# A change to a kernel

A Trainium2 kernel in raw Bass. Each change is traced through the code before it is run; then its result is given, and at the end why.

## The inputs

From the reference program:

~~~python
kernel_name = 'mk_prb_d2_jaxref_r8_5363b2'
~~~

The reference program's inputs, by name, type and shape:

~~~text
L0_attn_x: float32 [4, 512, 256]
L0_attn_Wq: float32 [2048, 256]
L0_attn_Wkv: float32 [256, 256]
L0_attn_Wkvh: float32 [32, 256]
L0_attn_Wg: float32 [32, 256]
L0_attn_Wout: float32 [256, 2048]
L0_ffn_gate: float32 [256, 32]
L0_ffn_gate_up_proj: float32 [32, 256, 192]
L0_ffn_down_proj: float32 [32, 96, 256]
L1_attn_Wq: float32 [256, 256]
L1_attn_bq: float32 [256]
L1_attn_Wk: float32 [256, 64]
L1_attn_bk: float32 [64]
L1_attn_Wv: float32 [256, 64]
L1_attn_bv: float32 [64]
L1_attn_Wo: float32 [64, 256]
L1_attn_bo: float32 [256]
L1_ffn_norm_w: float32 [256]
L1_ffn_gate_w: float32 [32, 256]
L1_ffn_w13: float32 [32, 256, 256]
L1_ffn_w2: float32 [32, 128, 256]
L1_ffn_shared_gate_w: float32 [256, 128]
L1_ffn_shared_up_w: float32 [256, 128]
L1_ffn_shared_down_w: float32 [128, 256]
~~~

## The kernel

This version passes the check below. Parts that the changes do not touch are left out, as marked.

~~~python
from contextlib import ExitStack, contextmanager
import numpy as np
import concourse.bass as bass
import concourse.mybir as mybir
F32 = mybir.dt.float32
F32R = mybir.dt.float32r
BF16 = mybir.dt.bfloat16
I32 = mybir.dt.int32
U32 = mybir.dt.uint32
ALU = mybir.AluOpType
ACT = mybir.ActivationFunctionType
AX = mybir.AxisListType
P = 128
BATCH, SEQ, EMB = 4, 512, 256
TOKENS = BATCH * SEQ
TILES = TOKENS // P
ROWS = SEQ // P
KC = EMB // P
EXPERTS, TOPK = 32, 4
SLOT_TILES = 96
SLOTS = SLOT_TILES * P
USED_TILES = (TOKENS * TOPK + EXPERTS * (P - 1)) // P
UNROLL = 4
STEPS = 8
EARLY_TILES = 6
CAP1 = 2 * TOKENS * TOPK // EXPERTS
OUT_OF_RANGE = 1 << 16
XW = EMB + 2 * TOPK
EXPERT_AT, DEST_AT = EMB, EMB + TOPK
TRASH = UNROLL * P
PLACES = 8
ZEROS = 16
ZERO_W = SLOT_TILES * XW // ZEROS
LAST_ROW_TILE = CAP1 // P - 1
H0, D0, I0 = 16, 128, 96
H1, D1, I1 = 4, 16, 128
HP1 = 32
GROUPS1 = 4
MASKED = -1e30
PARTS_AT, W_PARTS_AT = 1024, 2 * KC * SEQ
PARTS_W = W_PARTS_AT + 2 * 2 * KC * P
PV0, PKH0, PG0, PGATE0 = 0, D0, D0 + 2 * H0, D0 + 4 * H0
PROJ0 = PGATE0 + EXPERTS
_CONST = dict(ident=P, before=P, upto=P, ones=P, mask=P, iota=EXPERTS, index=1, trash=UNROLL,
              cos0=SEQ, sin0=SEQ)
def const_at(name):
    at = 0
    for n, w in _CONST.items():
        if n == name:
            return at, at + w
        at += w
    raise KeyError(name)
CONST_W = sum(_CONST.values())
class Buffers:
    pass
def make_buffers(nc, ctx):
    s = Buffers()
    def sb(name, shape, dt=F32):
        t = ctx.enter_context(nc.sbuf_tensor(name, shape, dt))
        return t
    s.const = sb("const", [P, CONST_W])
    s.identb = sb("identb", [P, P], BF16)
    s.maskb = sb("maskb", [P, P], BF16)
    s.beforeb = sb("beforeb", [P, P], BF16)
    s.onesb = sb("onesb", [P, P], BF16)
    s.x = sb("x_res", [P, TILES, EMB])
    s.xn = sb("xn", [P, TILES, XW])
    xnT_at = nc.sbuf_base
    s.xnT = sb("xnT", [P, KC, TOKENS])
    s.xlow = nc.alloc_sbuf_tensor_at("xlow", [P, KC, TOKENS], F32R, offset=xnT_at)
    big_a_at = nc.sbuf_base
    s.big_a = sb("big_a", [P, 80 * 256])
    s.parts = nc.alloc_sbuf_tensor_at("parts", [P, PARTS_W], F32R, offset=big_a_at + 4 * PARTS_AT)
    s.parts1 = nc.alloc_sbuf_tensor_at("parts1", [P, 8 * SEQ], F32R, offset=big_a_at + 4 * 2 * SEQ)
    s.big_b = sb("big_b", [P, 32 * 256])
    probs_at = nc.sbuf_base
    s.probs = sb("probs", [P, 2, 1280])
    s.shift = nc.alloc_sbuf_tensor_at("shift", [P, 2, SEQ], F32R, offset=probs_at)
    s.onesr = nc.alloc_sbuf_tensor_at("onesr", [P, P], F32R, offset=probs_at + 4 * 2 * SEQ)
    s.probsT = sb("probsT", [P, 1280])
    s.qT = sb("qT", [P, 2, SEQ])
    s.kT = sb("kT", [P, 2, SEQ])
    s.wq = sb("wq", [P, 2, KC, P])
    s.work = sb("work", [P, 4 * SEQ])
    s.rope, s.khb = (s.work[:, 2 * SEQ * i:2 * SEQ * (i + 1)].rearrange("p (a n) -> p a n", a=2) for i in range(2))
    s.rope_a, s.rope_b = s.rope[:, 0], s.rope[:, 1]
    s.kh = sb("kh", [P, TILES, 2 * H0])
    s.weight = sb("weight", [P, TILES, TOPK])
    s.slot_w = sb("slot_w", [P, TOPK, TILES], I32)
    s.slot_r = sb("slot_r", [P, TOPK, TILES], I32)
    s.tile_expert = sb("tile_expert", [1, SLOT_TILES], I32)
    s.tile_tag = sb("tile_tag", [P, SLOT_TILES])
    s.place = sb("place", [P, PLACES], I32)
    s.place_f = sb("place_f", [P, UNROLL])
    s.last_tile = sb("last_tile", [P, 1], I32)
    s.logits = sb("logits", [P, TILES, EXPERTS])
    s.negmax = sb("negmax", [P, 2, ROWS])
    s.psumrow = sb("sumrow", [P, 2, ROWS])
    s.rsum = sb("rsum", [P, 2, ROWS])
    s.stats = sb("stats", [P, TILES, 6])
    s.meanvar = sb("meanvar", [P, TILES, 2])
    s.rstd = sb("rstd", [P, TILES])
    s.ps = [ctx.enter_context(nc.psum_tensor(f"bank{i}", [P, 512], F32)) for i in range(8)]
    def const(name):
        a, b = const_at(name)
        return s.const[:, a:b]
    s.c = const
    s.gu0 = s.big_a[:, 0:KC * EXPERTS * 2 * I0].rearrange("p (k n) -> p k n", k=KC)
    s.oT = [s.big_a[:, at * 256:(at + 32) * 256].rearrange("p (h n) -> p h n", h=H0) for at in (16, 48)]
    s.dn0 = s.big_a[0:I0, 48 * 256:80 * 256]
    s.wout = s.big_b[:, 0:16 * 256].rearrange("p (h n) -> p h n", h=H0)
    s.kpT = s.big_b[:, 16 * 256:24 * 256]
    s.vp = s.big_b[:, 24 * 256:32 * 256].rearrange("p (t n) -> p t n", t=TILES)
    s.gu1 = s.big_a[:, 0:KC * EXPERTS * 2 * I1].rearrange("p (k n) -> p k n", k=KC)
    s.dn1 = s.big_b[:, :]
    s.stacks = s.xlow[:].rearrange("p k (u n) -> p (k u) n", n=2 * SEQ)
    s.gath = [s.big_a[:, at:at + UNROLL * EMB].rearrange("p (j e) -> p j e", j=UNROLL) for at in (0, 64 * 256)]
# ... lines 118 to 121 left out
    def sem(name):
        made.append(nc.alloc_semaphore(name=f"{name}_{tag}"))
        return made[-1]
# ... lines 125 to 129 left out
        self.eng, self.sem, self.n = eng, sem, 0
# ... lines 131 to 134 left out
def norm_block0(nc, s, d, xs_zeroed):
    wcat = s.big_a[:, 0:KC * PROJ0].rearrange("p (k n) -> p k n", k=KC)
    wk = key_weights(s)
    zeros = s.big_a[:, 48 * 256:48 * 256 + ZERO_W]
    kg = s.big_a[:, 4096:4096 + TILES * 4 * H0].rearrange("p (t n) -> p t n", t=TILES)
    with signals(nc, "n0") as sem, ExitStack() as ctx:
        const_in, x_in, w_in, dest_in, zero_made = map(sem, ("const_in", "x_in0", "w_in0", "dest_in", "zero_made"))
# ... lines 142 to 147 left out
        def _(sp):
# ... lines 149 to 159 left out
            sp.wait_ge(zero_made, 1)
            xs = d["xs"].rearrange("(p r) e -> p (r e)", p=P)
            for c in range(ZEROS):
                sp.dma_start(xs[:, ZERO_W * c:ZERO_W * (c + 1)], zeros).then_inc(xs_zeroed, 16)
# ... lines 164 to 166 left out
        def _(pool):
            nc.gpsimd.memset(zeros, 0.0).then_inc(zero_made, 1)
# ... lines 169 to 195 left out
            nc.vector.tensor_copy(s.beforeb[:], s.c("before")).then_inc(cast, 1)
# ... lines 197 to 240 left out
def key_weights(s):
    return s.big_a[:, 56 * 256:56 * 256 + KC * P].rearrange("p (k n) -> p k n", k=KC)
# ... lines 243 to 252 left out
def attn1_view(s, name):
    at = TAIL1
    for n, w in _ATTN1.items():
        if n == name:
            return s.big_a[:, at:at + w]
# ... lines 258 to 261 left out
    at = 0
# ... lines 263 to 271 left out
    at = b % 2 * 4 * SEQ
    return [s.parts1[:, at + i * SEQ:at + (i + 1) * SEQ] for i in range(4)]
def route_block(nc, s, d, layer, xs_zeroed=None):
    n = TILES * EXPERTS
    at = ROUTE_AT
    def scratch(width=n):
        nonlocal at
        at += width
        return s.big_a[:, at - width:at]
# ... lines 281 to 284 left out
    onehot = [te(scratch()) for _ in range(TOPK)]
    picked = [te(scratch()) for _ in range(TOPK)]
# ... lines 287 to 290 left out
    slot_f, shifted_top = scratch(TOPK * TILES), tk(scratch(TOPK * TILES))
# ... lines 292 to 302 left out
    if layer == 0:
        ng = TILES * 2 * H0
        kg = s.big_a[:, PROJ_AT:PROJ_AT + TILES * 4 * H0].rearrange("p (t n) -> p t n", t=TILES)
        proj, gate = kg[:, :, 0:2 * H0], kg[:, :, 2 * H0:4 * H0]
        mag, logf, soft, cum = (te(s.big_a[:, GAIN_AT + i * ng:GAIN_AT + (i + 1) * ng]) for i in range(4))
        khT = s.probs[0:H0, :, :].rearrange("p a n -> p (a n)")[:, 0:TOKENS]
# ... lines 309 to 311 left out
    else:
        _, _, sg, su, sd = shared_weights(s)
        xfT = s.big_b[:, 0:KC * TOKENS].rearrange("p (k n) -> p k n", k=KC)
# ... lines 315 to 320 left out
        q_full, k_full = s.big_a[:, 0:SEQ], s.big_a[:, SEQ:2 * SEQ]
    with signals(nc, f"r{layer}") as sem, ExitStack() as ctx:
# ... lines 323 to 331 left out
        moved = [sem(f"moved{k}") for k in range(TOPK)]
# ... lines 333 to 364 left out
        def _(pool):
# ... lines 366 to 376 left out
            else:
# ... lines 378 to 391 left out
                for k in range(TOPK):
                    pool.wait_ge(moved[k], 16 * EARLY_TILES)
        @block.scalar
        def _(act):
# ... lines 396 to 399 left out
            if layer == 0:
# ... lines 401 to 412 left out
                for c in range(4):
                    act.wait_ge(kh_turned, c + 1)
                    a(khT[:, c * 512:(c + 1) * 512], s.ps[4 + c][0:H0, :], ACT.Copy, scale=D0 ** -0.5).then_inc(khT_ready, 1)
# ... lines 416 to 434 left out
        def _(pe):
# ... lines 436 to 448 left out
                nc.tensor.matmul(ENDS[:, :], ntile, s.c("before")[0:EXPERTS, 0:2 * EXPERTS],
                                 start=True, stop=True).then_inc(ends_done, 1)
# ... lines 451 to 455 left out
            def running_sum(step, tri):
# ... lines 457 to 460 left out
                for b in range(BATCH):
                    for j in range(1, ROWS):
                        w, at = 2 * H0, b * ROWS * 2 * H0
# ... lines 464 to 467 left out
            if layer == 0:
# ... lines 469 to 482 left out
                for c in range(4):
                    for i in range(4):
                        mm = nc.tensor.transpose(s.ps[4 + c][0:H0, i * P:(i + 1) * P], s.kh[:, 4 * c + i, 0:H0], s.c("ident"))
# ... lines 486 to 533 left out
        def _(dve):
# ... lines 535 to 572 left out
            v.tensor_tensor(shifted_top, top[:, :, 0:TOPK], top[:, :, 0:1].to_broadcast([P, TILES, TOPK]),
                            ALU.subtract).then_inc(top_ready, 1)
            link(v.tensor_copy(argf, arg))
            for k in range(TOPK):
                ins = v.tensor_tensor(onehot[k], over_tiles(s.c("iota")), over_experts(argf[:, :, k]), ALU.is_equal)
                if k % 2:
                    link(ins)
                    ins = v.tensor_tensor(pair[k // 2], onehot[k - 1], onehot[k], ALU.add)
                    if k == TOPK - 1:
                        link(ins)
            v.tensor_tensor(many, pair[0], pair[1], ALU.add).then_inc(many_ready, 1)
            v.tensor_scalar(s.xn[:, :, EXPERT_AT:DEST_AT], argf[:, :, 0:TOPK], float(1 + EXPERTS * layer), None,
# ... lines 585 to 594 left out
            else:
                link(v.tensor_scalar(ntile_i, rows, float(CAP1), float(P - 1), ALU.min, ALU.add))
# ... lines 597 to 601 left out
            v.tensor_tensor(s.weight[:], shifted_top, rowsum.unsqueeze(2).to_broadcast([P, TILES, TOPK]), ALU.mult)
            if layer == 1:
                dve.wait_ge(ranked, 1)
                link(v.tensor_scalar(over, te(RANK[:, :]), float(CAP1), float(OUT_OF_RANGE), ALU.is_ge, ALU.mult))
# ... lines 606 to 613 left out
            else:
                link(v.scalar_tensor_tensor(out=rd, in0=te(RANK[:, :]), scalar=float(CAP1 - 1), in1=over_tiles(offset),
                                            op0=ALU.min, op1=ALU.add))
                link(v.tensor_tensor(rd, rd, over, ALU.add))
            for k in range(TOPK):
                ins = v.tensor_tensor(picked[k], onehot[k], rd, ALU.mult)
            link(ins)
            for k in range(TOPK):
                ins = v.tensor_reduce(slot_f[:, k * TILES:(k + 1) * TILES], picked[k], AX.X, ALU.add)
            link(ins)
            slots = slot_f.rearrange("p (k t) -> p k t", k=TOPK)
            if layer == 0:
                link(v.tensor_copy(s.slot_r[:], slots))
            else:
                v.tensor_copy(s.slot_w[:], slots).then_inc(slots_done, 1)
                kept = kept_weight(s)
                v.scalar_tensor_tensor(out=kept[:], in0=slot_f.rearrange("p (k t) -> p t k", k=TOPK),
                                       scalar=float(OUT_OF_RANGE), in1=s.weight[:], op0=ALU.is_lt, op1=ALU.mult)
            dve.wait_ge(row_done, 1)
            if layer == 1:
                offset_of = picked[0].rearrange("p t e -> p (t e)")[0:EXPERTS, 0:EXPERTS]
                v.scalar_tensor_tensor(out=offset_of, in0=ENDS[0:EXPERTS, 0:EXPERTS], scalar=0.0,
                                       in1=s.c("ident")[0:EXPERTS, 0:EXPERTS], op0=ALU.add, op1=ALU.mult,
                                       accum_out=s.place_f[0:EXPERTS, 0:1]).then_inc(place_found, 1)
                dve.wait_ge(place_found, 1)
                v.tensor_scalar(s.last_tile[0:EXPERTS, :], s.place_f[0:EXPERTS, 0:1], float(LAST_ROW_TILE),
                                float(USED_TILES - 1), ALU.add, ALU.min)
                link(v.tensor_scalar(s.tile_tag[:], TILE_ROW[:, :], float(1 + EXPERTS), None, ALU.add))
            v.tensor_copy(s.tile_expert[:], TILE_ROW[0:1, :]).then_inc(row_read, 1)
            if layer == 0:
                return
            for b in range(1, BATCH):
                hidden(b - 1)
                take(b)
                add_down(b - 1)
            hidden(BATCH - 1)
            add_down(BATCH - 1)
def kept_weight(s):
    return s.slot_r.bitcast(F32).rearrange("p k t -> p (k t)").rearrange("p (t k) -> p t k", k=TOPK)
def route_scratch(s, i):
    at = ROUTE_AT + i * TILES * EXPERTS
    return s.big_a[:, at:at + TILES * EXPERTS].rearrange("p (t e) -> p t e", t=TILES)
def scatter_tile(nc, s, d, layer, t, scattered, choices=range(TOPK)):
    slot = s.slot_r if layer == 0 else s.slot_w
    for k in choices:
        nc.gpsimd.indirect_dma_start(
            out=d["xs"], out_offset=bass.IndirectOffsetOnAxis(ap=slot[:, k, t:t + 1], axis=0),
            in_=s.xn[:, t, :], in_offset=None, bounds_check=SLOTS - 1, oob_is_err=False,
        ).then_inc(scattered[k], 16)
ROW_AT = [0, P, 3 * P, 6 * P]
COL_AT = [0, 4 * P, 7 * P, 9 * P]
SCORE_BANK = [(1, 384), (2, 0), (1, 0), (0, 0)]
ORDER = (3, 2, 0, 1)
BANK_FULL = {3: 1, 2: 3, 0: 3, 1: 4}
TURN_BANK = [(3, 0), (4, 0), (5, 0), (4, 384)]
ORDER0 = (1, 3, 2, 0)
SCORED0 = {1: 1, 3: 2, 2: 4, 0: 4}
MAXED0 = {1: 1, 3: 2, 2: 4, 0: 4}
FREED0 = {1: 1, 3: 2, 2: 4}
TURN_BANK0 = [(3, 0), (4, 0), (2, 256), (4, 384)]
TURN_ORDER = (0, 1, 3, 2)
TURNED0 = {0: 1, 1: 3, 3: 3, 2: 4}
QUERY_AFTER = {2: 0, 4: 1, 6: 2, 7: 3, 9: 4, 10: 5}
QUERY_TERMS = [(k, wp, xp) for k in range(KC) for wp, xp in ((0, 0), (0, 1), (1, 0))]
LAST_BANKS = (5, 3, 4, 0)
def attention_block0(nc, s, d, rows, extra):
    NU = len(rows) * H0
    combining = extra == "combine"
    x_high = [s.parts[:, i * KC * SEQ:(i + 1) * KC * SEQ].rearrange("p (k n) -> p k n", k=KC) for i in range(len(rows))]
    x_low = [s.xlow[:, :, b * SEQ:(b + 1) * SEQ] for b in rows]
    w_parts = [s.parts[:, W_PARTS_AT + i * 2 * KC * P:W_PARTS_AT + (i + 1) * 2 * KC * P].rearrange(
        "p (j k n) -> p j k n", j=2, k=KC) for i in range(2)]
    added = []
    for u in range(NU):
        if combining:
            added += [("row", u // 2, 2 * (u % 2)), ("row", u // 2, 2 * (u % 2) + 1)]
        if u >= H0 and u % 4 == 3:
            added.append(("out", u // H0 - 1, u % H0 // 4))
    added += [("out", len(rows) - 1, i) for i in range(ROWS)]
    added_at = {x: n + 1 for n, x in enumerate(added)}
    def tile_of(x):
        return x[1] if x[0] == "row" else rows[x[1]] * ROWS + x[2]
    def added_before(x):
        n = added_at[x] - 1
        return max([m + 1 for m in range(n) if tile_of(added[m]) == tile_of(x)], default=0)
    with signals(nc, f"a{rows[0]}") as sem, ExitStack() as ctx:
        xhigh, xlow, whigh, wlow = map(sem, ("xhigh", "xlow", "whigh", "wlow"))
        q_done, rope_part, q_ready, k_ready = map(sem, ("q_done", "rope_part", "q_ready", "k_ready"))
        scored, maxed, exped, rsum_ready, prob_ready = map(sem, ("scored", "maxed", "exped", "rsum", "prob"))
        turned, out_a, weighted, o_ready = map(sem, ("turned", "outa", "weighted", "o_ready"))
        wout_done, x_added = map(sem, ("wout_done", "x_added"))
        w_in = [sem(f"wq_in{i}") for i in range(2)]
        kh_in = [sem(f"kh_in{i}") for i in range(2)]
        gathered = [sem(f"gathered{i}") for i in range(UNROLL)]
        gu_in, stat, aggr = map(sem, ("gu_in", "stat", "aggr"))
        block = ctx.enter_context(nc.Block())
        @block.sync
        def _(sp):
            wq = d["wq0"].rearrange("(h k p) n -> p h k n", k=KC, p=P)
            for u in range(NU):
                bi, h, par = u // H0, u % H0, u % 2
                if u >= 2:
                    sp.wait_ge(wlow, u - 1)
                sp.dma_start(s.wq[:, par], wq[:, h]).then_inc(w_in[par], 16)
                if u >= 2:
                    sp.wait_ge(k_ready, u - 1)
                b = rows[bi]
                sp.dma_start(s.khb[:, par], d["khT"][h:h + 1, b * SEQ:(b + 1) * SEQ].to_broadcast([P, SEQ])
                             ).then_inc(kh_in[par], 16)
            if extra == "scatter":
                sp.wait_ge(q_done, NU)
                sp.wait_ge(wout_done, ROWS * (len(rows) - 1))
                sp.dma_start(s.gu0, d["gu0"].rearrange("(k p) n -> p k n", p=P)).then_inc(gu_in, 16)
                sp.wait_ge(gu_in, 16)
        @block.gpsimd
        def _(pool):
            def split_low(u):
                par = u % 2
                pool.wait_ge(whigh, u + 1)
                if u >= 2:
                    pool.wait_ge(q_done, u - 1)
                nc.gpsimd.tensor_tensor(w_parts[1][:, par], s.wq[:, par], w_parts[0][:, par].bitcast(F32),
                                        ALU.subtract).then_inc(wlow, 1)
            split_low(0)
            split_low(1)
            for u in range(NU):
                b, par = rows[u // H0], u % 2
                pool.wait_ge(kh_in[par], 16 * (u // 2 + 1))
                if u >= 2:
                    pool.wait_ge(scored, ROWS * (u - 1))
                nc.gpsimd.tensor_tensor(s.kT[:, par], s.kpT[:, b * SEQ:(b + 1) * SEQ], s.khb[:, par],
                                        ALU.mult).then_inc(k_ready, 1)
                if 1 <= u < NU - 1:
                    split_low(u + 1)
                pool.wait_ge(rope_part, u + 1)
                nc.gpsimd.tensor_tensor(s.qT[:, par], s.rope_a, s.rope_b, ALU.add).then_inc(q_ready, 1)
                t = u // 2
                for k in (2 * (u % 2), 2 * (u % 2) + 1):
                    if combining:
                        if t:
                            pool.wait_ge(x_added, added_at["row", t - 1, k])
                        nc.gpsimd.indirect_dma_start(
                            out=s.gath[0][:, k], out_offset=None, in_=d["ys"],
                            in_offset=bass.IndirectOffsetOnAxis(ap=s.slot_r[:, k, t:t + 1], axis=0),
                        ).then_inc(gathered[k], 16)
                    else:
                        scatter_tile(nc, s, d, 0, t, gathered, (k,))
            if not combining:
                for k in range(TOPK):
                    pool.wait_ge(gathered[k], 16 * TILES)
        @block.tensor
        def _(pe):
            def query_waits(u):
                pe.wait_ge(whigh, u + 1)
                pe.wait_ge(wlow, u + 1)
                pe.wait_ge(xhigh, u // H0 + 1)
                pe.wait_ge(xlow, u // H0 + 1)
                if u:
                    pe.wait_ge(rope_part, u)
            def query_term(u, n):
                k, wp, xp = QUERY_TERMS[n]
                bi, last = u // H0, n == len(QUERY_TERMS) - 1
                mm = nc.tensor.matmul(s.ps[6][:, :], w_parts[wp][:, u % 2, k, :], (x_high, x_low)[xp][bi][:, k, :],
                                      start=n == 0, stop=last)
                if last:
                    mm.then_inc(q_done, 1)
            def scores(u):
                par = u % 2
                pe.wait_ge(q_ready, u + 1)
                pe.wait_ge(k_ready, u + 1)
                for i in ORDER0:
                    if u and i in FREED0:
                        pe.wait_ge(exped, ROWS * (u - 1) + FREED0[i])
                    if u >= 2 and i == 1:
                        pe.wait_ge(out_a, ROWS * (u - 1))
                    bank, at = SCORE_BANK[i]
                    w = (i + 1) * P
                    nc.tensor.matmul(s.ps[bank][:, at:at + w], s.qT[:, par, i * P:(i + 1) * P], s.kT[:, par, 0:w],
                                     start=True, stop=False)
                    nc.tensor.matmul(s.ps[bank][:, at + w - P:at + w], s.identb[:], s.maskb[:],
                                     start=False, stop=True).then_inc(scored, 1)
            def turn_and_query(u, ahead):
                par, n = u % 2, 0
                pe.wait_ge(prob_ready, ROWS * u + ROWS)
                if u:
                    pe.wait_ge(out_a, ROWS * u)
                for j in TURN_ORDER:
                    bank, at = TURN_BANK0[j]
                    if j == 2 and u + 1 < NU:
                        pe.wait_ge(exped, ROWS * (u + 1) + 1)
                    for i in range(j, ROWS):
                        mm = nc.tensor.transpose(s.ps[bank][:, at + (i - j) * P:at + (i - j + 1) * P],
                                                 s.probs[:, par, ROW_AT[i] + j * P:ROW_AT[i] + (j + 1) * P], s.c("ident"))
                        if i == ROWS - 1:
                            mm.then_inc(turned, 1)
                        n += 1
                        if ahead < NU and n in QUERY_AFTER:
                            if QUERY_AFTER[n] == 0:
                                query_waits(ahead)
                            query_term(ahead, QUERY_AFTER[n])
            def values(u):
                if u:
                    pe.wait_ge(o_ready, u)
                for n, j in enumerate(TURN_ORDER):
                    w = (ROWS - j) * P
                    pe.wait_ge(out_a, ROWS * u + n + 1)
                    mm = nc.tensor.matmul(s.ps[7][:, j * P:], s.vp[:, rows[u // H0] * ROWS + j, :],
                                          s.probsT[:, COL_AT[j]:COL_AT[j] + w], start=n == 0, stop=n == ROWS - 1)
                mm.then_inc(weighted, 1)
            def project(bi, i, heads, bank):
                for h in heads:
                    mm = nc.tensor.matmul(s.ps[bank][:, 0:EMB], s.oT[bi][:, h, i * P:(i + 1) * P], s.wout[:, h, :],
                                          start=h == 0, stop=h == H0 - 1)
                if H0 - 1 in heads:
                    mm.then_inc(wout_done, 1)
            def project_quarter(u):
                bi, i, q = u // H0 - 1, u % H0 // 4, u % 4
                pe.wait_ge(o_ready, H0 * bi + 4 * q + 4)
# ... lines 832 to 840 left out
            for u in range(NU):
# ... lines 842 to 848 left out
                if u >= H0:
# ... lines 850 to 856 left out
            project(bi, 0, range(H0 - 1), LAST_BANKS[0])
# ... lines 858 to 860 left out
            for i in range(1, ROWS):
                project(bi, i, range(H0 - 1), LAST_BANKS[i])
                if i == 1:
                    pe.wait_ge(o_ready, NU)
                    project(bi, 0, (H0 - 1,), LAST_BANKS[0])
                project(bi, i, (H0 - 1,), LAST_BANKS[i])
        @block.vector
        def _(dve):
# ... lines 869 to 916 left out
            for u in range(NU):
# ... lines 918 to 927 left out
                if u >= H0 and u % 4 == 3:
                    add_out(u // H0 - 1, u % H0 // 4, 5)
# ... lines 930 to 945 left out
        def _(act):
# ... lines 947 to 966 left out
            def outs(u):
                bi, h = u // H0, u % H0
                if u:
                    act.wait_ge(weighted, u)
                for j in TURN_ORDER:
# ... lines 972 to 974 left out
                    nc.scalar.activation(s.probsT[:, COL_AT[j]:COL_AT[j] + w], s.ps[bank][:, at:at + w], ACT.Copy,
                                         scale=s.kh[:, rows[bi] * ROWS + j, H0 + h:H0 + h + 1]).then_inc(out_a, 1)
            def heads_out(u):
                act.wait_ge(weighted, u + 1)
                nc.scalar.activation(s.oT[u // H0][:, u % H0, :], s.ps[7][:, :], ACT.Copy).then_inc(o_ready, 1)
# ... lines 980 to 996 left out
def expert_block(nc, s, d, layer):
# ... lines 998 to 1008 left out
        at = UNROLL * XW
# ... lines 1010 to 1012 left out
    matched = s.wq[:].rearrange("p a k n -> p (a k n)")[:, 0:2 * TOPK].rearrange("p (j k) -> p j k", j=2)
    with signals(nc, f"e{layer}") as sem, ExitStack() as ctx:
# ... lines 1015 to 1048 left out
        if layer == 1:
            @block.gpsimd
            def _(pool):
                for i in range(N):
# ... lines 1053 to 1058 left out
                    nc.gpsimd.indirect_dma_start(
                        out=d["yk"], out_offset=bass.IndirectOffsetOnAxis(ap=s.place[:, i % PLACES:i % PLACES + 1], axis=0),
# ... lines 1061 to 1199 left out
def norm_block1(nc, s, d):
    xn1 = s.big_a[:, 0:TILES * EMB].rearrange("p (t e) -> p t e", t=TILES)
    xfT = s.big_b[:, 0:KC * TOKENS].rearrange("p (k n) -> p k n", k=KC)
# ... lines 1203 to 1315 left out
def attention_block1(nc, s, d):
# ... lines 1317 to 1326 left out
    with signals(nc, "c") as sem, ExitStack() as ctx:
# ... lines 1328 to 1332 left out
        moved = [sem(f"moved{i}") for i in range(TOPK)]
# ... lines 1334 to 1336 left out
        def _(sp):
# ... lines 1338 to 1347 left out
            sp.wait_ge(dropped, 2 * TOPK)
# ... lines 1349 to 1364 left out
        def _(pool):
            link = Link(pool, dropped)
            full, part = route_scratch(s, 9), route_scratch(s, TOPK)
            for k in range(TOPK):
# ... lines 1369 to 1373 left out
            late = [(t, k) for t in range(EARLY_TILES, TILES) for k in range(TOPK)]
# ... lines 1375 to 1378 left out
            for k in range(TOPK):
# ... lines 1380 to 1528 left out
def combine_block1(nc, s, d):
    planes = s.big_a[:, 0:TILES * TOPK * EMB].rearrange("p (k t e) -> p k t e", k=TOPK, t=TILES)
    last = s.big_b[0:EXPERTS, 0:EMB]
    droppedT = s.big_b[0:EXPERTS, EMB:EMB + TOKENS]
    at = EMB + TOKENS
    diag = s.big_b[:, at:at + len(DIAGONAL) * TOKENS].rearrange("p (k t n) -> p k t n", k=len(DIAGONAL), t=TILES)
    weight = kept_weight(s)
    direct = [k for k in range(TOPK) if k not in DIAGONAL]
    PAIRS = TILES // 2
    with signals(nc, "m") as sem, ExitStack() as ctx:
# ... lines 1539 to 1542 left out
        yk = d["yk"][TRASH:, :].rearrange("(k t p) e -> p k t e", k=TOPK, t=TILES)
        ADDS = 2 * len(direct) + 1
        def load(eng, g, k):
            eng.dma_start(planes[:, k, 2 * g:2 * g + 2], yk[:, k, 2 * g:2 * g + 2]).then_inc(plane_in[g], 16)
# ... lines 1547 to 1579 left out
        def _(pe):
# ... lines 1581 to 1584 left out
            for g in range(PAIRS):
# ... lines 1586 to 1588 left out
                pe.wait_ge(plane_in[g], 16 * TOPK)
                pe.wait_ge(diag_ready, 2 * len(DIAGONAL) * (g + 1))
                for i in range(2):
                    t, at = 2 * g + i, i * EMB
                    for n, k in enumerate(DIAGONAL):
                        nc.tensor.matmul(s.ps[bank][:, at:at + EMB], diag[:, n, t], planes[:, k, t], start=n == 0, stop=False)
# ... lines 1595 to 1600 left out
        def _(dve):
            v = nc.vector
            for g in range(PAIRS):
                dve.wait_ge(plane_in[g], 16 * TOPK)
                for n, k in enumerate(direct):
                    for i in range(2):
# ... lines 1607 to 1609 left out
                        v.scalar_tensor_tensor(out=s.x[:, t, :], in0=planes[:, k, t], scalar=weight[:, t, k:k + 1],
# ... lines 1611 to 1623 left out
def constants():
    i = np.arange(P)
    c = np.zeros((P, CONST_W), np.float32)
# ... lines 1627 to 1648 left out
def layout(inputs):
    w = {k: np.asarray(v) for k, v in inputs.items()}
    const, rotate1 = constants()
    out = {"const": const, "rotate1": rotate1, "x": w["L0_attn_x"].reshape(TOKENS, EMB)}
    kvT = w["L0_attn_Wkv"].T
    token = np.arange(TOKENS).reshape(TILES, P)
    dest = TRASH + token.T[:, :, None] + TOKENS * np.arange(TOPK)[None, None, :]
    out["dest"] = dest.reshape(P, TILES * TOPK).astype(np.float32)
    out["wcat0"] = np.concatenate([kvT[:, D0:], w["L0_attn_Wkvh"].T, w["L0_attn_Wg"].T, w["L0_ffn_gate"]], axis=1)
    out["wk0"] = kvT[:, 0:D0]
    out["wq0"] = w["L0_attn_Wq"].T.reshape(KC, P, H0, D0).transpose(2, 0, 1, 3).reshape(H0 * KC * P, D0)
# ... lines 1660 to 1664 left out
    def spread(a, parts):
        picked = a[..., np.concatenate(parts)]
        return picked.reshape(*picked.shape[:-2], -1)
# ... lines 1668 to 1691 left out
def program(nc, d):
    with ExitStack() as ctx:
# ... lines 1694 to 1698 left out
        attention_block0(nc, s, d, [0, 1], "scatter")
# ... lines 1700 to 1706 left out
def kernel(**inputs):
# ... lines 1708 to 1711 left out
    d = {name: nc.dram_tensor(f"in_{name}", a.shape, mybir.dt.float32, kind="ExternalInput").ap()
         for name, a in arrays.items()}
    for name, shape in dict(khT=(H0, TOKENS), stack1=(BATCH, 3, P, 2, SEQ), xs=(SLOTS, XW), ys=(USED_TILES * P, EMB),
                             yk=(TRASH + TOPK * TOKENS, EMB), last=(USED_TILES, EMB)).items():
        d[name] = nc.dram_tensor(f"{name}_dram", shape, mybir.dt.float32).ap()
    d["out"] = nc.dram_tensor("out", (TOKENS, EMB), mybir.dt.float32, kind="ExternalOutput").ap()
# ... lines 1718 to 1720 left out
~~~

## The check

Each version is built for the chip and then run in the instruction-level simulator with its race detector on. The run must end, and the outputs must be finite and agree with the reference within bounds. A version can fail by a data race, a semaphore race, a deadlock, NaN or inf, wrong values, a read of memory that it has not written, or a refusal by the build. The simulator fills memory that was never written with NaN and refuses most reads of bytes that still belong to an earlier tile.

## Change 1, to the kernel above

~~~diff
--- before.py
+++ after.py
@@ -23,7 +23,7 @@
 UNROLL = 4
 STEPS = 8
 EARLY_TILES = 6
-CAP1 = 2 * TOKENS * TOPK // EXPERTS
+CAP1 = 128
 OUT_OF_RANGE = 1 << 16
 XW = EMB + 2 * TOPK
 EXPERT_AT, DEST_AT = EMB, EMB + TOPK
~~~

### Trace

1. The diff has one hunk. `CAP1 = 2 * TOKENS * TOPK // EXPERTS` becomes `CAP1 = 128`. It names no buffer, bank or semaphore. `CAP1` is used in `LAST_ROW_TILE = CAP1 // P - 1`, in the `ntile_i` line, in `over`, and in the clamp inside `rd`. All three of those lines belong to layer 1's routing.

2. Old value: TOKENS = 4 * 512 = 2048, TOPK = 4, EXPERTS = 32, so 2 * 2048 * 4 / 32 = 512. The new value is 128. `LAST_ROW_TILE` goes from 3 to 0. Layer 0 takes other branches, and every use sits in an `else` of the layer test or under `if layer == 1`, so layer 0's results stay.

3. Shapes and space: no shape contains `CAP1`. `SLOT_TILES` = 96, and `USED_TILES` = (8192 + 32 * 127) // 128 = 12256 // 128 = 95; both are independent of it. No allocation moves.

4. Does any immediate become illegal? `v.tensor_scalar(ntile_i, rows, float(CAP1), float(P - 1), ALU.min, ALU.add)` now has 128.0 and 127.0. `float(CAP1 - 1)` is 127.0 and `float(LAST_ROW_TILE)` is 0.0. These are ordinary fp32 immediates on the Vector engine. Nothing there for the build to refuse.

5. Tile counts: for an expert with 256 rows, old: min(256, 512) + 127 = 383, two tiles. New: min(256, 128) + 127 = 255, one tile. For 0 rows: 127, zero tiles. For 600 rows: old 639, four tiles; new 255, one tile. At most 32 tiles are then occupied out of 95.

6. Does a slot index leave `xs`? A kept rank is 0..127 plus the expert's offset, at most 31 * 128 + 127 = 4095, below SLOTS = 12288. A rank of 128 or more gets `over` = 65536 added, and `scatter_tile` has `bounds_check=SLOTS - 1, oob_is_err=False`, so that row is skipped. Values up to about 70000 are exact in fp32. No access error follows, and two experts' kept rows do not overlap.

7. Is `last_tile` still valid? `place_f` plus 0, min 94, lies in 0..94 for `last` with 95 rows. It names the tile holding rank 127, matching the new clamp. For an expert with no rows it names a following tile, still in range. Bounds close.

8. Do semaphore counts change? The DMA waits such as `pool.wait_ge(moved[k], 16 * EARLY_TILES)` count instructions, not rows kept. Loops over `N`, `TILES` and `TOPK` are static. No printed increment depends on `CAP1`, so no new ordering or hang arises.

9. How many assignments are affected? There are 2048 * 4 = 8192 assignments over 32 experts, mean 256. The new capacity keeps at most 32 * 128 = 4096. So at least 4096 assignments, half, are at rank 128 or above, whatever the routing.

10. What happens to their contribution? `kept` is `(slot_f < 65536) * weight`, so it is 0 for them. `combine_block1` multiplies `planes[:, k, t]` by that zero and uses `last` with `droppedT`, from the names a replacement row per expert. Every dropped token would receive the expert's output for the row at rank 127 instead of the output for its own row. In the passing code this concerned only ranks from 512 up.

11. Could this equal the reference? The reference's capacity is not printed, but the passing code's formula gives 512. For ranks 128..511 the old code computes each token's own expert output, and the new code cannot, since the row never enters `xs`. At least half the layer 1 expert terms alter, weighted by normalised gates. Only a very loose bound would hide that.

12. Could NaN come first? A dropped assignment gets no row in `yk` from the indirect write in `expert_block`, while `combine_block1` loads all of `yk[TRASH:, :]`. Zero times a NaN would be NaN. No printed line fills `yk` beforehand, but the lines at 164 to 165, 1338 to 1347, 1349 to 1364 and 1053 to 1058 are left out, and the dropped path was deliberately designed to tolerate such rows. This stays possible, not shown.

13. Weighing: bounds, space and waits hold. The certain fault is that at least 4096 assignments lose their own expert output. Finite wrong values are the likeliest first failure; NaN from unwritten `yk` rows is the second candidate.

Verdict before the run: it gives wrong values (chance of passing: 5 in 100).

### Result

The version produced NaN or inf.

~~~text
NonfiniteError: yk_dram has 10752 nan elements, 16.40625%
~~~

## Why change 1 failed

Another version passed the same check. Against the failing version:

~~~diff
--- before.py
+++ after.py
@@ -23,7 +23,7 @@
 UNROLL = 4
 STEPS = 8
 EARLY_TILES = 6
-CAP1 = 128
+CAP1 = 2 * TOKENS * TOPK // EXPERTS
 OUT_OF_RANGE = 1 << 16
 XW = EMB + 2 * TOPK
 EXPERT_AT, DEST_AT = EMB, EMB + TOPK
@@ -706,6 +706,9 @@
         kh_in = [sem(f"kh_in{i}") for i in range(2)]
         gathered = [sem(f"gathered{i}") for i in range(UNROLL)]
         gu_in, stat, aggr = map(sem, ("gu_in", "stat", "aggr"))
+        zero_made, zeroed = sem("zero_made"), sem("zeroed")
+        zeros = s.big_a[:, 0:TOPK * TOKENS * EMB // (P * H0)]
+        planes = d["yk"][TRASH:, :].rearrange("(p r) e -> p (r e)", p=P)
         block = ctx.enter_context(nc.Block())
         @block.sync
         def _(sp):
@@ -720,7 +723,13 @@
                 b = rows[bi]
                 sp.dma_start(s.khb[:, par], d["khT"][h:h + 1, b * SEQ:(b + 1) * SEQ].to_broadcast([P, SEQ])
                              ).then_inc(kh_in[par], 16)
+                if extra == "scatter" and u < H0:
+                    if u == 0:
+                        sp.wait_ge(zero_made, 1)
+                    at = u * zeros.shape[1]
+                    sp.dma_start(planes[:, at:at + zeros.shape[1]], zeros).then_inc(zeroed, 16)
             if extra == "scatter":
+                sp.wait_ge(zeroed, 16 * H0)
                 sp.wait_ge(q_done, NU)
                 sp.wait_ge(wout_done, ROWS * (len(rows) - 1))
                 sp.dma_start(s.gu0, d["gu0"].rearrange("(k p) n -> p k n", p=P)).then_inc(gu_in, 16)
@@ -734,6 +743,8 @@
                     pool.wait_ge(q_done, u - 1)
                 nc.gpsimd.tensor_tensor(w_parts[1][:, par], s.wq[:, par], w_parts[0][:, par].bitcast(F32),
                                         ALU.subtract).then_inc(wlow, 1)
+            if extra == "scatter":
+                nc.gpsimd.memset(zeros, 0.0).then_inc(zero_made, 1)
             split_low(0)
             split_low(1)
             for u in range(NU):
~~~

`yk` is a fresh DRAM tensor from `nc.dram_tensor(f"{name}_dram", shape, mybir.dt.float32)`, so the simulator fills it with NaN. The printed writer of its rows is the indirect DMA to `out=d["yk"]` in layer 1's expert block, one row per assignment that reached a slot. With `CAP1 = 128`, a rank of 128 or more receives `OUT_OF_RANGE`, the scatter into `xs` skips it, and its `yk` row is never written.

`load` in `combine_block1` reads `yk[:, k, 2 * g:2 * g + 2]` regardless of drops: 128 * 2 * 256 = 65536 elements. The message gives 10752 / 65536 = 16.40625%, which is 42 whole rows of 256, so such a load is likely the one stopped.

The deciding rule is the checker's: unwritten memory is NaN. Restoring `CAP1` to 512 removes the extra drops. The added DMAs zero 16 * 1024 columns on 128 rows, all 2097152 elements, which cures unwritten rows for any remaining drop. Zeroing alone would leave the capacity at 128.

A chip is likely harmed (not run). Stale rows may hold NaN, and a zero weight does not neutralise NaN, especially through the `diag` matmul. Finite stale data would still leave at least 4096 assignments without their own expert output.

The trace in hindsight. Step 12 went wrong. It reached the exact hazard, then set it aside because "the dropped path was deliberately designed to tolerate such rows". Nothing printed supports that tolerance: `kept` only zeroes a weight, and zero times NaN is NaN. The printed allocation, the indirect write and the unconditional `load` of `yk[TRASH:, :]` showed the order: unwritten rows are read before any output is compared. Step 13 therefore ranked finite wrong values above NaN, the wrong way round.

Step 9's bound of at least 4096 drops holds, and made unwritten rows certain unless another line filled them. Step 10's substitution by the row at rank 127 rests partly on names and was not run. The second fault, wrong values, is absent from the passing version, whose capacity is 512. The original kernel has the same unfilled `yk`; it was likely protected because no rank reached 512 on these inputs, an inference from its pass.

To carry over. When a capacity constant falls, count the assignments dropped and find who writes each dropped row before an unconditional read of the whole buffer; a zero weight does not make an unwritten row safe.
